# A change to a kernel

A Trainium2 kernel in raw Bass. Each change is traced through the code before it is run; then its result is given, and at the end why.

## The inputs

From the reference program:

~~~python
kernel_name = 'mk_conv_preact_d4_conv_nhwc256_r4_08f536'
~~~

The reference program's inputs, by name, type and shape:

~~~text
x: float32 [8, 16, 16, 64]
L0_conv_weight: float32 [144, 16, 16]
L0_conv_bias: float32 [16, 16]
L0_conv_gamma: float32 [16]
L0_conv_beta: float32 [16]
L0_conv_alpha: float32 [1]
L1_conv_Wq: float32 [64, 64]
L1_conv_Wk: float32 [64, 64]
L1_conv_Wv: float32 [64, 64]
L1_conv_w_lr: float32 [64]
L1_conv_w_forget: float32 [64]
L1_conv_w_eta: float32 [64]
L1_conv_w1_0: float32 [64, 128]
L1_conv_w2_0: float32 [128, 64]
L1_conv_w1_1: float32 [64, 128]
L1_conv_w2_1: float32 [128, 64]
L2_conv_W_qkv: float32 [192, 64]
L3_conv_in_w: float32 [64, 192]
L3_conv_in_b: float32 [192]
L3_conv_out_w: float32 [64, 64]
L3_conv_out_b: float32 [64]
L3_conv_gamma: float32 [64]
L3_conv_beta: float32 [64]
~~~

## The kernel

This version passes the check below. Parts that the changes do not touch are left out, as marked.

~~~python
from contextlib import ExitStack
import numpy as np
import concourse.bass as bass
from concourse import mybir
F32 = mybir.dt.float32
BF16 = mybir.dt.bfloat16
ALU = mybir.AluOpType
ACT = mybir.ActivationFunctionType
AX_X = mybir.AxisListType.X
B, H, W, C = 8, 16, 16, 64
BH, J = 2, 4
HW = H * W
POS = J * HW
NT = 2 * POS
P = 128
E1 = 128
NS = H
TOK = B * W
NK = 9
PADW = H + 6
NHD = 8
BANK = 512
GEPS = 1e-5
GC = 0.044715
GS = float(np.sqrt(2.0 / np.pi))
EXP_PARTS = ((0, 4), (4, NK))
NORM_BANK = (7, 7, 5)
UP_BANKS = ((0, 1, 3, 7), (0, 1, 2, 3))
POOL_SET = {"zero": 1, "inv512": 2, "xpad": 3, "bd": 5, "kv": 7, "scan": 11}
ROWS_HIDDEN = (0, 2)
GRAD_SCALE = 2.0 / (W * C)
MAX_LR = 0.1
CONST_COLS = {}
def _const_layout():
    at = 0
    for name, width in (("ident", P), ("pair_half", P), ("sum16", P), ("ones64", P), ("dup64", P),
                        ("center", C), ("center_t", P), ("half_sel", 2 * P), ("tok_sel", J * P), ("gate_scale", 2),
                        ("eps", 1), ("head_sum", 2 * 32)):
        CONST_COLS[name] = (at, at + width)
        at += width
    return at
NCONST = _const_layout()
PARAM_COLS = {}
def _param_layout():
    at = 0
    for name, width in (("conv_bias", 2), ("conv_gamma", 2), ("conv_beta", 2), ("conv_alpha", 1), ("wk", P), ("wv", P),
                        ("wq", P), ("gates", 6), ("mats_e", 2 * C), ("w1_0", E1), ("w1_1", E1), ("attn_q", P),
                        ("attn_k", P), ("attn_v", P), ("scan_w", 3 * P), ("scan_b", 3), ("out_w", P), ("out_b", 1),
                        ("ln_gamma", 1), ("ln_beta", 1)):
        PARAM_COLS[name] = (at, at + width)
        at += width
    return at
NPARAM = _param_layout()
def conv_attn_scan_kernel(nc, xs_d, band_d, const_d, param_d, out_d):
    ctx = ExitStack()
    with ctx:
        def sb(name, shape):
            return ctx.enter_context(nc.sbuf_tensor(name, shape, F32))
        sems = {}
        def sem(name):
            if name not in sems:
                sems[name] = ctx.enter_context(nc.semaphore(name))
            return sems[name]
        ps = ctx.enter_context(nc.psum_tensor("ps", [P, 8, BANK], F32))
        psf = ps[:, :, :].rearrange("p b n -> p (b n)")
        const = sb("const_sb", [P, NCONST])
        param = sb("param_sb", [P, NPARAM])
        def cst(name, rows=P):
            a, b = CONST_COLS[name]
            return const[0:rows, a:b]
        def par(name):
            a, b = PARAM_COLS[name]
            return param[:, a:b]
        ident = cst("ident")
        def carve(arena):
            at = [0]
            def take(*dims):
                n = int(np.prod(dims))
                flat = arena[:, at[0]:at[0] + n]
                at[0] += n
                if len(dims) == 1:
                    return flat
                names = "abc"[:len(dims)]
                return flat.rearrange(f"p ({' '.join(names)}) -> p {' '.join(names)}", **dict(zip(names, dims)))
            return take
        arena_conv = sb("arena_conv", [P, 1536 + 1056 + 2048])
        arena_mem = sb("arena_mem", [P, 3 * 512 * 3 + 512 * 6])
        arena_att = sb("arena_att", [P, 2 * J * PADW * PADW + 2 * POS + NK * P + 2 * P])
        conv_cols, mem_cols, att_cols = carve(arena_conv), carve(arena_mem), carve(arena_att)
        xs = sb("xs_sb", [P, 2, BANK])
# ... lines 91 to 103 left out
        xc = sb("xc", [P, POS])
        xn = sb("xn", [P, POS])
        nst = sb("nst", [P, J, 6])
        nmv = sb("nmv", [P, J, 2])
# ... lines 108 to 159 left out
        aq = kraw
        kpad = att_cols(J, PADW, PADW)
        vpad = att_cols(J, PADW, PADW)
        prod2 = att_cols(2, POS)
        mx = att_cols(P)
        att = att_cols(NK, P)
        rs = att_cols(P)
        attx = (qraw, qt)
        ex = silu_ex[:, 0:NK * P]
        acc = hf
        prod = (prod2[:, 0], prod2[:, 1], uf[:, 0:POS], uf[:, POS:2 * POS])
        def momentum(m, pairs=slice(0, J)):
            return ps[:, pairs, P * m:P * m + P]
        def by_pair(buf):
            return buf.rearrange("p (j n) -> p j n", n=P)
        th1 = ps[:, 4, P:2 * P]
        def acc_half(i):
            return slice(i * POS // 2, (i + 1) * POS // 2)
        ROW = W * (H + 1)
# ... lines 179 to 200 left out
        NWC = 4
        def seq_w(buf, lo, hi):
            return buf[:, :].rearrange("p (b w s) -> p b s w", w=W, s=H + 1)[:, lo:hi, 1:H + 1, :]
        def seq_b(buf, n):
            return buf[:, :].rearrange("p (w h s) -> p s h w", w=W, h=H)[:, 1 + 2 * n:3 + 2 * n]
        def seqs_b(buf, wc):
            n = W // NWC * H * (B + 1)
            return buf[:, wc * n:(wc + 1) * n]
        def bhw(ap, n=B):
            return ap.rearrange("p (b h w) -> p b h w", b=n, h=H)
        def shifted(buf, n):
            dy, dx = 3 * (n // 3), 3 * (n % 3)
            return buf[:, :, dy:dy + H, dx:dx + W]
        block = ctx.enter_context(nc.Block())
        @block.sync
        def _(sp):
            sp.dma_start(xs[:, :, :], xs_d).then_inc(sem("x_in"), 16)
            sp.dma_start(const[:, :], const_d).then_inc(sem("const_in"), 16)
            sp.dma_start(band[:, :], band_d).then_inc(sem("band_in"), 16)
            sp.dma_start(param[:, :], param_d).then_inc(sem("param_in"), 16)
            for q, half_ready in enumerate(("xo_ready", "xo_last")):
                sp.wait_ge(sem(half_ready), 1)
                sp.dma_start(out_d[:, q, :, :], xo[:, q, :, :]).then_inc(sem("out_done"), 16)
            sp.wait_ge(sem("out_done"), 32)
        @block.gpsimd
        def _(pool):
# ... lines 227 to 230 left out
            pool.memset(v_neg[:, :], 0.0).then_inc(sem("pool_set"), 1)
            pool.memset(kpad[:, :, :, :], 0.0).then_inc(sem("pool_set"), 1)
            pool.memset(vpad[:, :, :, :], 0.0).then_inc(sem("pool_set"), 1)
            pool.wait_ge(sem("coef_ready"), 1)
            pool.sem_inc(sem("pool_past"), 1)
            with pool.Fori(0, NS) as t:
                def kept_hidden(m, new):
                    pool.wait_ge(sem(new), t + 1)
                    pool.sem_inc(sem("pool_past"), 1)
                    pool.tensor_tensor(qe[:, m, :].rearrange("p (b d) -> p b d", b=8),
                                       we[:, m, :].rearrange("p (b d) -> p b d", b=8),
                                       keep_e[:, bass.ts(t, 8)].unsqueeze(2).broadcast_to([P, 8, C]),
                                       ALU.mult).then_inc(sem("kept_" + new), 1)
                def kept_channels(kept, w, new, count):
                    pool.wait_ge(sem(new), count)
                    pool.sem_inc(sem("pool_past"), 1)
                    pool.tensor_tensor(by_pair(kept), by_pair(w), keep_d[:, bass.ts(t, J)].unsqueeze(2).broadcast_to([P, J, E1]),
                                       ALU.mult).then_inc(sem("kept_" + new), 1)
                def slope_factor(i, squared, ready, done):
                    pool.wait_ge(sem(squared), t + 1)
                    pool.sem_inc(sem("pool_past"), 1)
                    pool.tensor_scalar(z_e[:, i, :], z_sq[:, i, :], 6.0 * GC * GS, 2.0 * GS, ALU.mult, ALU.add).then_inc(sem("pool_link"), 1)
                    pool.wait_ge(sem(ready), t + 1)
                    pool.wait_ge(sem("pool_link"), 5 * t + 2 * i + 1)
                    pool.tensor_tensor(z_f[:, i, :], z_e[:, i, :], act_u[:, i, :], ALU.mult).then_inc(sem("pool_link"), 1)
                    pool.wait_ge(sem("pool_link"), 5 * t + 2 * i + 2)
                    pool.sem_inc(sem("pool_past"), 1)
                    pool.tensor_scalar(z_g[:, i, :], z_f[:, i, :], 1.0, -1.0, ALU.mult, ALU.add).then_inc(sem(done), 1)
                slope_factor(0, "z0_sq", "u0_ready", "factor0")
                slope_factor(1, "z1_sq", "u1_ready", "factor1")
                pool.wait_ge(sem("tanh0"), t + 1)
                pool.sem_inc(sem("pool_past"), 1)
                pool.tensor_scalar(z_t0[:, 1, :], z_t0[:, 0, :], 1.0, -1.0, ALU.mult, ALU.add).then_inc(sem("pool_link"), 1)
                pool.wait_ge(sem("factor0"), t + 1)
                pool.wait_ge(sem("pool_link"), 5 * t + 5)
                pool.tensor_tensor(z_p[:, 0, :], z_t0[:, 1, :], z_g[:, 0, :], ALU.mult).then_inc(sem("slope0"), 1)
                kept_channels(q10, w10, "w10_new", t + 1)
                kept_hidden(0, "w20_new")
                kept_channels(qe[:, 1, :], w11, "w11_new", t + 1)
                kept_hidden(2, "w21_new")
            def separators(buf, length):
                pool.memset(buf[:, :].rearrange("p (n s) -> p n s", s=length + 1)[:, :, 0], 0.0).then_inc(sem("pool_set"), 1)
            pool.wait_ge(sem("hf_done"), 2)
            separators(lam, H)
            separators(inp, H)
            for n in range(1, NK, 2):
                pool.wait_ge(sem("pv_ready"), n + 1)
                if n > 1:
                    pool.wait_ge(sem("odd_sum"), n // 2)
                pool.tensor_tensor(prod[0], prod[0], prod[1 + n // 2 % 2], ALU.add).then_inc(sem("odd_sum"), 1)
            pool.wait_ge(sem("pv_ready"), NK + 1)
            pool.tensor_tensor(xc[:, acc_half(0)], acc[:, acc_half(0)], xc[:, acc_half(0)], ALU.add).then_inc(sem("x3_ready"), 1)
            pool.wait_ge(sem("pv_ready"), NK + 2)
            separators(lam_b, B)
            separators(inp_b, B)
            def scan_input(n):
                pool.wait_ge(sem("silu"), n + 1)
                pool.wait_ge(sem("lam_ready"), 2 * n + 2)
                pool.tensor_tensor(seq_w(inp, 2 * n, 2 * n + 2), bhw(rest)[:, 2 * n:2 * n + 2], bhw(silu)[:, 2 * n:2 * n + 2],
                                   ALU.mult).then_inc(sem("inp_ready"), 1)
            def both_along_h(n):
                cols = slice(2 * n * ROW, 2 * (n + 1) * ROW)
                pool.wait_ge(sem("scan_w"), n + 1)
                pool.tensor_tensor(sw[:, cols], sw[:, cols], rw[:, cols], ALU.add).then_inc(sem("pool_sum"), 1)
            for n in range(3):
                scan_input(n)
            both_along_h(0)
            scan_input(3)
            for n in range(1, 4):
                both_along_h(n)
            for wc in range(NWC - 2):
                pool.wait_ge(sem("scan_b"), wc + 1)
                pool.tensor_tensor(seqs_b(fb, wc), seqs_b(fb, wc), seqs_b(rb, wc), ALU.add).then_inc(sem("pool_sum"), 1)
# ... lines 304 to 306 left out
        def _(act):
# ... lines 308 to 322 left out
            for n in (1, 0):
                if n == 0:
                    act.wait_ge(sem("bn_part"), 2)
                act.activation(xc[:, n * BANK:(n + 1) * BANK], ps[:, 2 + n, :], ACT.Copy).then_inc(sem("x1_ready"), 1)
            act.wait_ge(sem("nvar"), 1)
            act.activation(nsm[:, 2, :], nsm[:, 1, :], ACT.Sqrt, bias=cst("eps")).then_inc(sem("nstd"), 1)
            act.preload_act_table_set("gelu_apprx_tanh_and_others")
            act.wait_ge(sem("gate_done"), 1)
            act.activation(gates[:, :], psf[0:6, 0:POS], ACT.Tanh, scale=0.5).then_inc(sem("gate_sig"), 1)
            act.wait_ge(sem("kq_done"), 1)
            act.activation(sq[:, :, :], ps[:, 2:4, :], ACT.Square).then_inc(sem("kq_sq"), 1)
            act.preload_act_table_set("sqrt_and_others")
            act.activation(kraw[:, :], psf[:, 2 * BANK:4 * BANK], ACT.Copy).then_inc(sem("kraw"), 1)
            act.wait_ge(sem("kq_sum"), 1)
            act.activation(k_inv[:, :], ps[:, 0, 0:2 * J * BH], ACT.Sqrt).then_inc(sem("kq_norm"), 1)
# ... lines 338 to 341 left out
            for b2 in range(BH):
                act.activation(v_neg[:, :].rearrange("p (t j g w) -> p g t j w", t=NS, j=J, g=BH)[64 * b2:64 * b2 + 64, b2],
                               psf[64 * b2:64 * b2 + 64, 6 * BANK:8 * BANK].rearrange("p (j t w) -> p t j w", j=J, t=NS),
                               ACT.Copy, scale=-1.0).then_inc(sem("v_ready"), 1)
            act.activation(qraw[:, :], psf[:, 4 * BANK:6 * BANK], ACT.Copy).then_inc(sem("qraw"), 1)
            act.wait_ge(sem("kq_sum"), 2)
            act.activation(q_inv[:, :], ps[:, 0, 2 * J * BH:4 * J * BH], ACT.Sqrt).then_inc(sem("kq_norm"), 1)
            act.preload_act_table_set("gelu_apprx_tanh_and_others")
            act.wait_ge(sem("kbd_ready"), 1)
            act.activation(k_now[:, :], k_all[:, 0:P], ACT.Copy).then_inc(sem("k_now"), 1)
            with act.Fori(0, NS) as t:
                def hidden(i, done, ready, squared):
                    act.wait_ge(sem(done), t + 1)
                    act.activation(act_u[:, i, :], ps[:, 4, P * i:P * i + P], ACT.Gelu_apprx_tanh).then_inc(sem(ready), 1)
                    act.activation(z_sq[:, i, :], ps[:, 4, P * i:P * i + P], ACT.Square).then_inc(sem(squared), 1)
                def tanh(i, out, y, th):
                    act.wait_ge(sem(y), t + 1)
                    act.activation(out, z_y[:, i, :], ACT.Tanh, scale=GS * GC).then_inc(sem(th), 1)
                def turned(bank, m, tp, cp, scale=1.0):
                    act.wait_ge(sem(tp), t + 1)
                    act.activation(we[:, 1, :] if m == 1 else wd[:, m, :], ps[:, bank, :], ACT.Copy, scale=scale).then_inc(sem(cp), 1)
                def evicted(out, bank, col, done, ready):
                    act.wait_ge(sem(done), t + 1)
                    act.activation(out, ps[:, bank, col:col + P], ACT.Copy).then_inc(sem(ready), 1)
                hidden(0, "z0_done", "u0_ready", "z0_sq")
                evicted(h1bd[:, :], 5, 0, "h1_ps", "h1_ready")
                turned(6, 1, "w11_tp", "w11_e")
                hidden(1, "z1_done", "u1_ready", "z1_sq")
                turned(7, 2, "w21_tp", "w21_d", -0.5)
                evicted(rbd[:, :], 5, 0, "h2_ps", "r_ready")
                tanh(1, th1, "y1", "tanh1")
                tanh(0, z_t0[:, 0, :], "y0", "tanh0")
                turned(6, 0, "w20_tp", "w20_d", -0.5)
                act.wait_ge(sem("lr_tp"), t + 1)
                act.activation(tok_lr[:, :, :], ps[:, 7, :].rearrange("p (s n) -> p s n", s=4), ACT.Copy,
                               scale=lrn[:, bass.ds(t, 1)]).then_inc(sem("tok_lr"), 1)
                evicted(dhbd[:, :], 4, 3 * P, "dh1_ps", "dh1_ready")
                act.wait_ge(sem("raw_tp"), t + 1)
                act.activation(tok_raw[:, 0:3, :], ps[:, 6, 0:3 * P].rearrange("p (s n) -> p s n", s=3), ACT.Copy)\
                   .then_inc(sem("tok_raw"), 1)
                evicted(dh_tok[:, :], 7, 0, "dh1_tp", "dh_tok")
                act.activation(k_now[:, :], k_all[:, bass.ds(t * P + P, P)], ACT.Copy).then_inc(sem("k_now"), 1)
            act.wait_ge(sem("wm_tp"), 1)
            act.activation(w10m[:, :], ps[:, 6, 0:E1], ACT.Copy, scale=1.0 / B).then_inc(sem("wm_ready"), 1)
            for i in range(2):
                for n in range(4):
                    act.wait_ge(sem("zf_done"), 4 * i + n + 1)
                    act.activation(uf[:, n * BANK:(n + 1) * BANK], ps[:, UP_BANKS[i][n], :], ACT.Gelu_apprx_tanh).then_inc(sem("uf_ready"), 1)
                if i == 0:
                    act.wait_ge(sem("wm_tp"), 2)
                    act.activation(w11m[:, :], ps[:, 6, 0:E1], ACT.Copy, scale=1.0 / B).then_inc(sem("wm_ready"), 1)
            act.wait_ge(sem("nvar"), 2)
            act.activation(nsm[:, 2, :], nsm[:, 1, :], ACT.Sqrt, bias=cst("eps")).then_inc(sem("nstd"), 1)
            act.wait_ge(sem("pool_set"), POOL_SET["kv"])
            act.wait_ge(sem("aqkv_done"), 3)
            act.activation(vpad[:, :, 3:3 + H, 3:3 + W], bhw(psf[:, 4 * BANK:6 * BANK], J), ACT.Copy).then_inc(sem("av_ready"), 1)
            dph_scale = float((C // NHD) ** -0.5)
            for half, (first, end) in enumerate(EXP_PARTS):
                act.wait_ge(sem("sub_ready"), half + 1)
                act.activation(ex[:, first * P:end * P], att[:, first:end, :].rearrange("p k n -> p (k n)"), ACT.Exp,
                               scale=dph_scale).then_inc(sem("exp_done"), 1)
            def spread_heads(n, slot):
                if n >= 2:
                    act.wait_ge(sem("att_tp"), n - 1)
                act.activation(attx[n % 2][:, :].rearrange("p (h d) -> p h d", d=C // NHD),
                               psf[:, 6 * BANK + slot * P:6 * BANK + (slot + 1) * P].unsqueeze(2).broadcast_to([P, P, C // NHD]),
                               ACT.Copy).then_inc(sem("attx_ready"), 1)
            for n in range(NK + 1):
                if n in (0, 4, 8):
                    act.wait_ge(sem("p_tp"), n // 4 + 1)
                spread_heads(n, n % 8)
            act.wait_ge(sem("nvar"), 3)
            act.activation(nsm[:, 2, :], nsm[:, 1, :], ACT.Sqrt, bias=cst("eps")).then_inc(sem("nstd"), 1)
            act.preload_act_table_set("sigmoid_and_others")
            act.wait_ge(sem("pool_set"), POOL_SET["scan"])
            for n in range(4):
                act.wait_ge(sem("feat_done"), 2 * n + 1)
                act.activation(seq_w(lam, 2 * n, 2 * n + 2), bhw(ps[:, n, :], 2), ACT.Sigmoid, bias=par("scan_b")[:, 0:1])\
                   .then_inc(sem("lam_ready"), 1)
                if n == 0:
                    act.wait_ge(sem("cm_ready"), 1)
                act.wait_ge(sem("feat_done"), 2 * n + 2)
                act.activation(sig_i[:, n * BANK:(n + 1) * BANK], ps[:, 4 + n, :], ACT.Sigmoid, bias=par("scan_b")[:, 1:2])\
                   .then_inc(sem("sig_ready"), 1)
                act.activation(rest[:, n * BANK:(n + 1) * BANK], ps[:, n, :], ACT.Sigmoid, scale=-1.0, bias=forget_neg[:, :])\
                   .then_inc(sem("lam_ready"), 1)
                act.activation(seq_b(lam_b, n), bhw(ps[:, n, :], 2), ACT.Sigmoid, bias=par("scan_b")[:, 0:1])\
                   .then_inc(sem("lam_b"), 1)
            for n in range(4):
                act.wait_ge(sem("inp_ready"), n + 1)
                act.activation(seq_b(inp_b, n), seq_w(inp, 2 * n, 2 * n + 2), ACT.Copy).then_inc(sem("inp_b"), 1)
            for n in range(4):
                act.wait_ge(sem("feat_done"), 8 + n + 1)
                act.activation(og[:, n * BANK:(n + 1) * BANK], ps[:, n, :], ACT.Sigmoid, bias=par("scan_b")[:, 2:3])\
                   .then_inc(sem("og_ready"), 1)
            act.preload_act_table_set("sqrt_and_others")
            def root(q):
                act.wait_ge(sem("yvar"), 2 * q + 2)
                act.activation(yv[:, q * B:(q + 1) * B], yv[:, q * B:(q + 1) * B], ACT.Sqrt, scale=1.0 / C, bias=cst("eps"))\
                   .then_inc(sem("ystd"), 1)
# ... lines 442 to 449 left out
        def _(dve):
            linked = [0]
            def link(ins):
                linked[0] += 1
                ins.then_inc(sem("dve_link"), 1)
                dve.wait_ge(sem("dve_link"), linked[0])
            dve.wait_ge(sem("gsum0"), 1)
            dve.tensor_reduce(gst[:, 0, :], ps[:, 0, :].rearrange("p (g k) -> p g k", k=2), AX_X, ALU.add)
            link(dve.tensor_reduce(gst[:, 1, :], ps[:, 1, :].rearrange("p (g k) -> p g k", k=2), AX_X, ALU.add))
            link(dve.tensor_tensor(gst[:, 2, :], gst[:, 0, :], gst[:, 0, :], ALU.mult))
            dve.tensor_tensor(gst[:, 2, :], gst[:, 1, :], gst[:, 2, :], ALU.subtract).then_inc(sem("gvar0"), 1)
            def group_cols(row):
                return gst[:, row, :].rearrange("p (b g) -> p b g", b=B).unsqueeze(3).broadcast_to([P, B, C // 2, 2])
            def inner(q):
                return xpad[:, q, :, 1:C + 1].rearrange("p b (g k) -> p b g k", k=2)
            dve.wait_ge(sem("pool_set"), POOL_SET["xpad"])
            def less_mean(q):
                return dve.tensor_tensor(inner(q), xs[:, q, :].rearrange("p (b g k) -> p b g k", b=B, k=2), group_cols(0), ALU.subtract)
            less_mean(0)
            dve.wait_ge(sem("gstd0"), 1)
            link(dve.reciprocal(gst[:, 3, :], gst[:, 3, :]))
            for q in range(2):
                if q == 1:
# ... lines 473 to 479 left out
            mean, var = cmv[:, :, 0], cmv[:, :, 1]
            link(dve.tensor_tensor(csum[:, 0, :], mean, par("conv_bias"), ALU.add))
            link(dve.tensor_tensor(csum[:, 1, :], csum[:, 0, :], csum[:, 0, :], ALU.mult))
            dve.tensor_tensor(csum[:, 1, :], csum[:, 1, :], var, ALU.add).then_inc(sem("csum"), 1)
# ... lines 484 to 487 left out
            dve.wait_ge(sem("cstd"), 1)
            link(dve.reciprocal(csm[:, 2, :], csm[:, 2, :]))
            link(dve.tensor_tensor(csm[:, 4, :], csm[:, 2, :], par("conv_gamma"), ALU.mult))
            link(dve.tensor_tensor(csm[:, 3, :], par("conv_bias"), csm[:, 0, :], ALU.subtract))
            link(dve.tensor_tensor(csm[:, 3, :], csm[:, 3, :], csm[:, 4, :], ALU.mult))
            link(dve.tensor_tensor(csm[:, 5, :], csm[:, 3, :], par("conv_beta"), ALU.add))
            dve.tensor_scalar(alpha_n[:, :], par("conv_alpha"), -1.0, None, ALU.mult)
            dve.tensor_scalar(csm[:, 6:8, :], csm[:, 4:6, :], -1.0, None, ALU.mult).then_inc(sem("caff"), 1)
            for m in range(2):
# ... lines 497 to 501 left out
            def group_norm(n):
                for j in (2, 3, 0, 1) if n == 2 else range(J):
                    if n == 2 and j == 0:
                        dve.wait_ge(sem("x3_ready"), 1)
                    src = xc
                    if n == 0:
                        if j == 0:
                            dve.wait_ge(sem("x1_tp"), 1)
                        if j == 2:
                            dve.wait_ge(sem("x1_ready"), 1)
                        src = psf[:, 2 * BANK:4 * BANK]
                    dve.bn_stats(nst[:, j, :], src[:, j * HW:(j + 1) * HW]).then_inc(sem("bn_part"), 1)
                if n == 0:
# ... lines 515 to 526 left out
                dve.wait_ge(sem("nstd"), n + 1)
                link(dve.reciprocal(nsm[:, 5, :], nsm[:, 2, :]))
                for j in range(J):
                    dve.tensor_scalar(xn[:, j * HW:(j + 1) * HW], xc[:, j * HW:(j + 1) * HW], nsm[:, 0, j:j + 1],
                                      nsm[:, 5, j:j + 1], ALU.subtract, ALU.mult).then_inc(sem("xn_ready"), 1)
            group_norm(0)
            for n, buf, done in ((0, we[:, 0, :], "w20_new"), (1, qe[:, 2, :], "kept_w21_new")):
                dve.tensor_copy(buf.rearrange("p (b d) -> p b d", b=8),
                                par("mats_e")[:, n * C:(n + 1) * C].unsqueeze(1).broadcast_to([P, 8, C])).then_inc(sem(done), 1)
            dve.tensor_copy(by_pair(w11), par("w1_1").unsqueeze(1).broadcast_to([P, J, E1])).then_inc(sem("w11_new"), 1)
            dve.tensor_copy(by_pair(w10), par("w1_0").unsqueeze(1).broadcast_to([P, J, E1])).then_inc(sem("w10_new"), 1)
            dve.wait_ge(sem("gate_sig"), 1)
            link(dve.tensor_reduce(gsum[:, :], gates[:, :].rearrange("p (n w) -> p n w", w=W), AX_X, ALU.add))
            dve.tensor_scalar(vals[:, :], gsum[:, :], cst("gate_scale", 6)[:, 0:1], cst("gate_scale", 6)[:, 1:2], ALU.mult, ALU.add)\
               .then_inc(sem("vals"), 1)
            dve.wait_ge(sem("kq_norm"), 1)
            link(dve.tensor_scalar(k_inv[:, :], k_inv[:, :], 1e-12, None, ALU.max))
            link(dve.reciprocal(k_inv[:, :], k_inv[:, :]))
            dve.tensor_copy(nrm[:, :].rearrange("p (n c) -> p n c", c=C),
                            k_inv[:, :].unsqueeze(2).broadcast_to([P, 2 * J * BH, C])).then_inc(sem("k_spread"), 1)
# ... lines 547 to 549 left out
            for b2 in range(BH):
                s = slice(64 * b2, 64 * b2 + 64)
                last = dve.tensor_tensor(kbd[:, :].rearrange("p (t j g w) -> p g t j w", t=NS, j=J, g=BH)[s, b2],
                                         kraw[s, :].rearrange("p (j t w) -> p t j w", j=J, t=NS),
                                         psf[s, 2 * BANK:4 * BANK].rearrange("p (j t w) -> p t j w", j=J, t=NS), ALU.mult)
            last.then_inc(sem("kbd_ready"), 1)
            dve.wait_ge(sem("coef_ps"), 1)
# ... lines 557 to 564 left out
            link(dve.tensor_scalar(q_inv[:, :], q_inv[:, :], 1e-12, None, ALU.max))
            link(dve.reciprocal(q_inv[:, :], q_inv[:, :]))
            dve.tensor_copy(hf[:, :].rearrange("p (n c) -> p n c", c=C),
                            q_inv[:, :].unsqueeze(2).broadcast_to([P, 2 * J * BH, C])).then_inc(sem("q_spread"), 1)
            dve.wait_ge(sem("coef_ready"), 1)
            dve.wait_ge(sem("g21"), 1)
            def updated(m, new, grad, count):
                dve.wait_ge(sem(grad), count)
                dve.wait_ge(sem("kept_" + new), count)
                dve.tensor_tensor(by_pair(w11 if m == 1 else we[:, m, :]), momentum(m), by_pair(qe[:, m, :]), ALU.add)\
                   .then_inc(sem(new), 1)
            def updated_w10(count):
                dve.wait_ge(sem("g10"), count)
                dve.wait_ge(sem("kept_w10_new"), count)
                dve.tensor_tensor(by_pair(w10), momentum(3), by_pair(q10), ALU.add).then_inc(sem("w10_new"), 1)
            with dve.Fori(0, NS) as t:
                def mom_scale(m):
                    v = momentum(m)
                    if m in ROWS_HIDDEN:
                        v = v.rearrange("p j (g d) -> p j g d", d=C)
                        eta = eta_e[:, bass.ts(t, 8)].rearrange("p (j g) -> p j g", j=J).unsqueeze(3).broadcast_to([P, J, BH, C])
                    else:
                        eta = eta_d[:, bass.ts(t, J)].unsqueeze(2).broadcast_to([P, J, E1])
                    dve.tensor_tensor(v, v, eta, ALU.mult).then_inc(sem("scaled"), 1)
                def arg(i, squared, y):
                    dve.wait_ge(sem(squared), t + 1)
                    dve.scalar_tensor_tensor(z_y[:, i, :], z_sq[:, i, :], 1.0 / GC, ps[:, 4, P * i:P * i + P], ALU.add, ALU.mult)\
                       .then_inc(sem(y), 1)
# ... lines 593 to 614 left out
            dve.wait_ge(sem("inv_tp"), 2)
            dve.tensor_tensor(qt[:, :], qraw[:, :], psf[:, 4 * BANK:6 * BANK], ALU.mult).then_inc(sem("qt_ready"), 1)
            dve.wait_ge(sem("w20_new"), NS + 1)
            link(dve.tensor_reduce(wms[:, 0, :], we[:, 0, :].rearrange("p (b d) -> p d b", b=8), AX_X, ALU.add))
            dve.tensor_scalar(wme[:, 0, :], wms[:, 0, :], 1.0 / B, None, ALU.mult).then_inc(sem("wm_sum"), 1)
            dve.wait_ge(sem("w21_new"), NS + 1)
            link(dve.tensor_reduce(wms[:, 2, :], we[:, 2, :].rearrange("p (b d) -> p d b", b=8), AX_X, ALU.add))
            dve.tensor_scalar(wme[:, 2, :], wms[:, 2, :], 1.0 / B, None, ALU.mult).then_inc(sem("wm_sum"), 1)
            dve.wait_ge(sem("hf_done"), 1)
            dve.tensor_tensor(hf[:, :], psf[:, 4 * BANK:6 * BANK], qt[:, :], ALU.add).then_inc(sem("hf_ready"), 1)
            dve.wait_ge(sem("hf_ready"), 1)
            link(dve.tensor_tensor(xh[:, :], xc[:, :], hf[:, :], ALU.add))
            dve.wait_ge(sem("hf_done"), 2)
            link(dve.tensor_tensor(xc[:, :], psf[:, 6 * BANK:8 * BANK], xh[:, :], ALU.add))
            group_norm(1)
            dve.tensor_scalar(wout[0:C, :], par("out_w")[0:C, 0:C], par("ln_gamma")[0:C], None, ALU.mult).then_inc(sem("wout"), 1)
            dve.wait_ge(sem("pool_set"), POOL_SET["kv"] - 1)
            dve.wait_ge(sem("aqkv_done"), 1)
            dve.tensor_copy(kpad[:, :, 3:3 + H, 3:3 + W], bhw(psf[:, 2 * BANK:4 * BANK], J)).then_inc(sem("ak_ready"), 1)
            dve.wait_ge(sem("ak_ready"), 1)
            dve.wait_ge(sem("aqkv_done"), 2)
            def gate_chunk(wc):
                n = W // NWC
                dve.wait_ge(sem("og_ready"), 4)
                dve.wait_ge(sem("sum_done"), wc + 1)
                dve.tensor_tensor(bhw(tot)[:, :, :, wc * n:(wc + 1) * n],
                                  ps[:, 4 + wc, :].rearrange("p (b w h) -> p b h w", b=B, w=n),
                                  bhw(og[:, :])[:, :, :, wc * n:(wc + 1) * n], ALU.mult).then_inc(sem("tot_ready"), 1)
            for n in range(NK):
                if n >= 4:
                    dve.wait_ge(sem("qk_sum"), n - 3)
                dve.tensor_tensor(bhw(prod[n % 4], J), bhw(psf[:, 0:2 * BANK], J), shifted(kpad, n), ALU.mult).then_inc(sem("qk_dve"), 1)
            scores = psf[:, 2 * BANK:2 * BANK + NK * P].rearrange("p (k n) -> p k n", k=NK)
            dve.wait_ge(sem("qk_sum"), NK)
            link(dve.tensor_reduce(mx[:, :], scores.rearrange("p k n -> p n k"), AX_X, ALU.max))
            for first, end in EXP_PARTS:
                dve.tensor_tensor(att[:, first:end, :], scores[:, first:end, :],
                                  mx[:, :].unsqueeze(1).broadcast_to([P, end - first, P]), ALU.subtract).then_inc(sem("sub_ready"), 1)
            dve.wait_ge(sem("av_ready"), 1)
            def att_cols_of(n):
                return psf[:, n % 3 * 2 * BANK:(n % 3 + 1) * 2 * BANK]
            def times_v(n):
                dve.wait_ge(sem("att_tp"), n + 1)
                if n >= 5 and n % 2:
                    dve.wait_ge(sem("odd_sum"), n // 2 - 1)
                if n >= 6 and n % 2 == 0:
                    dve.wait_ge(sem("even_sum"), n // 2 - 2)
                out = prod[1 + n // 2 % 2] if n % 2 else acc if n == 2 else prod[3] if n else prod[0]
                dve.tensor_tensor(bhw(out, J), bhw(att_cols_of(n), J), shifted(vpad, n), ALU.mult).then_inc(sem("pv_ready"), 1)
            def add_even(n):
                dve.wait_ge(sem("pv_ready"), n + 1)
                if n > 4:
                    dve.wait_ge(sem("even_sum"), n // 2 - 2)
                dve.tensor_tensor(acc[:, :], acc[:, :], prod[3], ALU.add).then_inc(sem("even_sum"), 1)
            for n in range(NK):
                times_v(n)
                if n == 1:
                    dve.wait_ge(sem("exp_done"), 2)
                    link(dve.tensor_reduce(rs[:, :], ex.rearrange("p (k n) -> p n k", k=NK), AX_X, ALU.add))
                    dve.reciprocal(rs[:, :], rs[:, :]).then_inc(sem("att_ready"), 1)
                if n in (5, 7):
                    add_even(n - 1)
            add_even(NK - 1)
            dve.wait_ge(sem("even_sum"), 3)
            dve.wait_ge(sem("odd_sum"), NK // 2)
            link(dve.tensor_tensor(acc[:, :], acc[:, :], prod[0], ALU.add))
            dve.wait_ge(sem("att_tp"), NK + 1)
            for half in (acc_half(0), acc_half(1)):
                dve.tensor_tensor(acc[:, half], acc[:, half], att_cols_of(NK)[:, half], ALU.mult).then_inc(sem("pv_ready"), 1)
            dve.wait_ge(sem("pv_ready"), NK + 2)
            link(dve.tensor_tensor(xc[:, acc_half(1)], acc[:, acc_half(1)], xc[:, acc_half(1)], ALU.add))
            group_norm(2)
            dve.wait_ge(sem("xrow_tp"), 1)
            dve.tensor_scalar(forget_neg[:, :], par("scan_b")[:, 0:1], -1.0, None, ALU.mult)
            dve.tensor_copy(cm[:, 0:C], cst("center"))
            dve.tensor_copy(cm[:, C:2 * C], ps[:, 4, 0:C])
            dve.tensor_copy(bout[:, :], ps[:, 4, C:2 * C]).then_inc(sem("cm_ready"), 1)
            dve.wait_ge(sem("cm_ready"), 1)
            dve.tensor_tensor(xrow[:, :, :, :].rearrange("p q j (g c) -> p (q j g) c", c=C),
                              psf[:, 6 * BANK:8 * BANK].rearrange("p (n c) -> p n c", c=C),
                              bout[:, :].unsqueeze(1).broadcast_to([P, 16, C]), ALU.add).then_inc(sem("xrow_ready"), 1)
            def silu_chunk(n):
                cols = slice(n * BANK, (n + 1) * BANK)
                dve.wait_ge(sem("sig_ready"), n + 1)
                dve.scalar_tensor_tensor(silu[:, cols], ps[:, 4 + n, :], par("scan_b")[:, 1:2], sig_i[:, cols], ALU.add, ALU.mult)\
                   .then_inc(sem("silu"), 1)
            def scan_along_h(n):
                rows = slice(2 * n * ROW, 2 * (n + 1) * ROW)
                dve.wait_ge(sem("lam_ready"), 2 * n + 1)
                dve.wait_ge(sem("inp_ready"), n + 1)
                dve.tensor_tensor_scan(sw[:, rows], lam[:, rows], inp[:, rows], 0.0, ALU.mult, ALU.add)
                dve.tensor_tensor_scan(rw[:, rows][:, ::-1], lam[:, rows][:, ::-1], inp[:, rows][:, ::-1], 0.0, ALU.mult, ALU.add)\
                   .then_inc(sem("scan_w"), 1)
# ... lines 708 to 723 left out
            for q in range(2):
                for n in (2 * q, 2 * q + 1):
                    dve.wait_ge(sem("ysq"), n + 1)
                    dve.tensor_reduce(yv[:, 4 * n:4 * n + 4], ysq[:, n * 4 * C:(n + 1) * 4 * C].rearrange("p (i c) -> p i c", c=C),
                                      AX_X, ALU.add).then_inc(sem("yvar"), 1)
                dve.wait_ge(sem("ystd"), q + 1)
                link(dve.reciprocal(yv[:, q * B:(q + 1) * B], yv[:, q * B:(q + 1) * B]))
                o = xo[:, q, :, :].rearrange("p j (g c) -> p g j c", g=BH)
                pr = psf[:, 2 * q * BANK:(2 * q + 2) * BANK].rearrange("p (g j s c) -> p s g j c", g=BH, j=J, s=2)[:, 1]
                rstd = yv[:, q * B:(q + 1) * B].rearrange("p (g j) -> p g j", g=BH).unsqueeze(3).broadcast_to([P, BH, J, C])
                dve.tensor_tensor(o, pr, rstd, ALU.mult).then_inc(sem("scaled_out"), 1)
# ... lines 735 to 737 left out
        def _(pe):
            def keep_warm(bank, n):
                for _ in range(n):
                    pe.matmul(ps[:, bank, :], zero_bf[:, 0:P], zero_bf[:, :], start=True, stop=True)
            def fill(bank, col, n, times=1):
                for _ in range(times):
                    pe.matmul(ps[:, bank, col:col + n], zero_bf[:, 0:P], zero_bf[:, 0:n], start=True, stop=True, skip_group_check=True)
# ... lines 745 to 770 left out
            for q in range(2):
                pe.wait_ge(sem("x1_rows"), q + 1)
                for j in range(J):
                    col = 2 * BANK + j * HW + q * P
                    mm = pe.transpose(psf[:, col:col + P], xs[:, q, j * P:(j + 1) * P], ident)
            mm.then_inc(sem("x1_tp"), 1)
            keep_warm(0, 8)
            def norm_group(n):
                pe.wait_ge(sem("npart"), n + 1)
                pe.matmul(ps[:, NORM_BANK[n], 0:2 * J], cst("pair_half"), nsm[:, 6:8, :].rearrange("p s j -> p (s j)"), start=True, stop=True)\
                  .then_inc(sem("ngroup"), 1)
# ... lines 782 to 784 left out
            def normalised(n, half):
                pe.wait_ge(sem("xn_ready"), n * J + (half + 1) * J // 2)
            def project(bank, w, src, norm=None):
                for n in range(2):
                    if norm is not None:
                        normalised(norm, n)
                    mm = pe.matmul(ps[:, bank + n, :], w, src[:, n * BANK:(n + 1) * BANK], start=True, stop=True)
                return mm
# ... lines 793 to 795 left out
            mm.then_inc(sem("gate_done"), 1)
            project(2, par("wk"), xn).then_inc(sem("kq_done"), 1)
            project(4, par("wq"), xn).then_inc(sem("kq_done"), 1)
            pe.wait_ge(sem("gate_sig"), 1)
            def square_sums(col, rows=range(2 * J)):
                for i in rows:
                    mm = pe.matmul(ps[:, 0, col + BH * i:col + BH * i + BH], sq[:, i // J, (i % J) * P:(i % J + 1) * P],
                                   cst("ones64")[:, 0:P:64], start=True, stop=True)
                return mm
            def turn_all(at, src):
                for i in range(2 * J):
                    mm = pe.transpose(psf[:, at * BANK + i * P:at * BANK + (i + 1) * P], src[:, i * P:(i + 1) * P], ident)
                return mm
            pe.wait_ge(sem("kq_sq"), 1)
            square_sums(0).then_inc(sem("kq_sum"), 1)
            project(6, par("wv"), xn).then_inc(sem("v_done"), 1)
            pe.wait_ge(sem("kraw"), 1)
            pe.wait_ge(sem("k_spread"), 1)
# ... lines 814 to 840 left out
            with pe.Fori(0, NS) as t:
                def by_halves(bank, col, w, x):
                    for j in range(J):
                        for h in range(2):
                            mm = pe.matmul(ps[64 * h:64 * h + 64, bank, col + 32 * j:col + 32 * j + 32],
                                           w[:, P * j + 64 * h:P * j + 64 * h + 64], x[:, 32 * j:32 * j + 32], start=True, stop=True)
                    return mm
                def by_image(bank, col, w, x):
                    for j in range(J):
                        for g in range(BH):
                            n = 32 * j + W * g
                            mm = pe.matmul(ps[64 * g:64 * g + 64, bank, col + n:col + n + W], w[:, P * j + 64 * g:P * j + 64 * g + 64],
                                           x[:, n:n + W], start=False, stop=True, skip_group_check=True)
                    return mm
                def plus(bank, col, x, start):
                    pe.matmul(ps[:, bank, col:col + P], ident, x, start=start, stop=False, skip_group_check=True)
                def turn(bank, col, x):
                    return pe.transpose(ps[:, bank, col:col + P], x, ident)
                def turn_weights(bank, w):
                    for j in range(J):
                        mm = turn(bank, P * j, w[:, P * j:P * j + P])
                    return mm
                def gradient(m, left, right):
                    for j in range(J):
                        mm = pe.matmul(ps[:, j, P * m:P * m + P], left[32 * j:32 * j + 32, :], right[32 * j:32 * j + 32, :],
                                       start=False, stop=False, skip_group_check=True)
                    return mm
# ... lines 868 to 920 left out
            def mean_of_images(w):
                for j in range(J):
                    mm = pe.matmul(ps[:, 6, 0:E1], cst("dup64"), w[:, j * E1:(j + 1) * E1], start=(j == 0), stop=(j == J - 1))
                return mm
# ... lines 925 to 929 left out
            def up(w, src, i):
                for n in range(4):
                    bh, half = n // 2, n % 2
                    if i:
                        pe.wait_ge(sem("uf_ready"), 4 * i)
                    pe.matmul(ps[:, UP_BANKS[i][n], :], w[64 * bh:64 * bh + 64, :], src[64 * bh:64 * bh + 64, half * BANK:(half + 1) * BANK],
                              start=True, stop=True).then_inc(sem("zf_done"), 1)
            def down(w, bank, i):
                for n in range(4):
                    bh, half = n // 2, n % 2
                    pe.wait_ge(sem("uf_ready"), 4 * i + n + 1)
                    mm = pe.matmul(ps[64 * bh:64 * bh + 64, bank + half, :], w, uf[:, n * BANK:(n + 1) * BANK], start=True, stop=True)
                mm.then_inc(sem("hf_done"), 1)
            pe.wait_ge(sem("w11_new"), NS + 1)
            pe.wait_ge(sem("w20_new"), NS + 1)
            pe.wait_ge(sem("w21_new"), NS + 1)
            up(w10m, qt, 0)
            mean_of_images(w11).then_inc(sem("wm_tp"), 1)
            pe.wait_ge(sem("wm_sum"), 1)
            down(wme[:, 0, :], 4, 0)
            pe.wait_ge(sem("wm_sum"), 2)
            pe.wait_ge(sem("wm_ready"), 2)
            keep_warm(7, 5)
            pe.wait_ge(sem("hf_ready"), 1)
            up(w11m, hf, 1)
            down(wme[:, 2, :], 6, 1)
            keep_warm(0, 14)
            norm_group(1)
            keep_warm(0, 5)
            project(2, par("attn_k"), xn, 1).then_inc(sem("aqkv_done"), 1)
            project(0, par("attn_q"), xn).then_inc(sem("aqkv_done"), 1)
            project(4, par("attn_v"), xn).then_inc(sem("aqkv_done"), 1)
            for n in range(NK):
                if n == NK - 1:
                    pe.wait_ge(sem("av_ready"), 1)
                pe.wait_ge(sem("qk_dve"), n + 1)
                for half in range(2):
                    for i in range(J):
                        mm = pe.matmul(psf[32 * i:32 * i + 32, 2 * BANK + n * P:2 * BANK + (n + 1) * P],
                                       cst("head_sum")[:, 32 * half:32 * half + 32], prod[n % 4][:, (2 * i + half) * P:(2 * i + half + 1) * P],
                                       start=(half == 0), stop=(half == 1))
                mm.then_inc(sem("qk_sum"), 1)
            def turn_probs(slot, src):
                return pe.transpose(psf[:, 6 * BANK + slot * P:6 * BANK + (slot + 1) * P], src, ident)
            keep_warm(6, 7)
            for half, (first, end) in enumerate(EXP_PARTS):
                pe.wait_ge(sem("exp_done"), half + 1)
                for n in range(first, min(end, 8)):
                    mm = turn_probs(n, ex[:, n * P:(n + 1) * P])
                mm.then_inc(sem("p_tp"), 1)
            for n in range(NK + 1):
                if n >= 3:
                    pe.wait_ge(sem("pv_ready"), n - 2)
                pe.wait_ge(sem("attx_ready"), n + 1)
                turn_all(n % 3 * 2, attx[n % 2]).then_inc(sem("att_tp"), 1)
                if n == 4:
                    pe.wait_ge(sem("att_ready"), 1)
                    turn_probs(0, ex[:, 8 * P:9 * P])
                    turn_probs(1, rs[:, :]).then_inc(sem("p_tp"), 1)
            pe.wait_ge(sem("pv_ready"), NK)
            keep_warm(6, 16)
            pe.wait_ge(sem("x3_ready"), 1)
            keep_warm(6, 8)
            norm_group(2)
            for q in range(2):
                for j in range(J):
                    col = 6 * BANK + (q * J + j) * P
                    pe.transpose(psf[:, col:col + P], xc[:, j * HW + q * P:j * HW + (q + 1) * P], ident)
            pe.wait_ge(sem("wout"), 1)
            pe.matmul(ps[:, 4, 0:C], cst("center_t", C), wout[0:C, :], start=True, stop=True)
            pe.matmul(ps[:, 4, C:2 * C], par("ln_beta")[0:C].broadcast_to([C, P]), par("out_w")[0:C, 0:C], start=True, stop=False)
            pe.matmul(ps[:, 4, C:2 * C], par("out_b")[0:C].broadcast_to([C, P]), cst("ident", C)[:, 0:C], start=False, stop=True)\
              .then_inc(sem("xrow_tp"), 1)
            keep_warm(0, 5)
            def feature(f, n, bank):
                bh, half = n // 2, n % 2
                pe.matmul(ps[:, bank, :], par("scan_w")[64 * bh:64 * bh + 64, f * P:(f + 1) * P],
                          xn[64 * bh:64 * bh + 64, half * BANK:(half + 1) * BANK], start=True, stop=True).then_inc(sem("feat_done"), 1)
            for n in range(4):
                if n < 2:
                    normalised(2, n)
                feature(0, n, n)
                if n == 0:
# ... lines 1013 to 1027 left out
            for bp in range(B // 2):
                pe.wait_ge(sem("pool_sum"), bp + 1)
                for wc in range(NWC):
                    pe.matmul(ps[:, 4 + wc, bp * BANK // 4:(bp + 1) * BANK // 4], ident,
                              sw[:, :].rearrange("p (b w s) -> p b w s", b=B, w=W)[:, 2 * bp:2 * bp + 2, wc * n:(wc + 1) * n, 1:],
                              start=False, stop=False)
            for wc in range(NWC):
                if wc < NWC - 2:
                    pe.wait_ge(sem("pool_sum"), B // 2 + wc + 1)
                else:
                    pe.wait_ge(sem("sb_ready"), wc - (NWC - 2) + 1)
                pe.matmul(ps[:, 4 + wc, :], ident, seqs_b(fb, wc).rearrange("p (n s) -> p s n", s=B + 1)[:, 1:, :],
                          start=False, stop=True).then_inc(sem("sum_done"), 1)
            pe.wait_ge(sem("og_ready"), 4)
            pe.wait_ge(sem("tot_ready"), NWC)
            for q in range(2):
                for b in range(B):
                    i = q * B + b
                    mm = pe.matmul(psf[:, i * P:(i + 1) * P], tot[:, (2 * b + q) * P:(2 * b + q + 1) * P], cm[:, :], start=True, stop=True)
                    if b % 4 == 3:
                        mm.then_inc(sem("out_mm"), 1)
def _constants():
    c = np.zeros((P, NCONST), np.float32)
    def put(name, value):
        a, b = CONST_COLS[name]
        v = np.asarray(value, np.float32).reshape(-1, b - a)
        c[:v.shape[0], a:b] = v
    i = np.arange(P)
    put("ident", np.eye(P))
    put("pair_half", 0.5 * (i[:, None] // 2 == i[None] // 2))
    put("sum16", (i[:, None] // 16 == i[None] // 16) / 16.0)
# ... lines 1059 to 1081 left out
def _block_diag(m):
    out = np.zeros((2 * m.shape[0], 2 * m.shape[1]), np.float32)
    out[:m.shape[0], :m.shape[1]] = m
    out[m.shape[0]:, m.shape[1]:] = m
    return out
def kernel(x, L0_conv_weight, L0_conv_bias, L0_conv_gamma, L0_conv_beta, L0_conv_alpha, L1_conv_Wq, L1_conv_Wk, L1_conv_Wv,
# ... lines 1088 to 1099 left out
    def put(name, value):
        a, b = PARAM_COLS[name]
        blk[:, a:b] = np.asarray(value).reshape(P, b - a)
    def rows16(v):
        return np.repeat(np.asarray(v).reshape(2, 8), 16, axis=1).T
    def twice(m):
        return np.concatenate([np.asarray(m)] * 2, axis=0)
# ... lines 1107 to 1131 left out
    args = [nc.dram_tensor(n, a.shape, F32, kind="ExternalInput").ap() for n, a in arrays.items()]
    out = nc.dram_tensor("out", (P, 2, J, P), F32, kind="ExternalOutput").ap()
# ... lines 1134 to 1138 left out
~~~

## The check

Each version is built for the chip and then run in the instruction-level simulator with its race detector on. The run must end, and the outputs must be finite and agree with the reference within bounds. A version can fail by a data race, a semaphore race, a deadlock, NaN or inf, wrong values, a read of memory that it has not written, or a refusal by the build. The simulator fills memory that was never written with NaN and refuses most reads of bytes that still belong to an earlier tile.

## Change 1, to the kernel above

~~~diff
--- before.py
+++ after.py
@@ -26,6 +26,8 @@
 EXP_PARTS = ((0, 4), (4, NK))
 NORM_BANK = (7, 7, 5)
 UP_BANKS = ((0, 1, 3, 7), (0, 1, 2, 3))
+POOL_QK = (3, 7)
+DVE_QK = (0, 1, 2, 4, 5, 6, 8)
 POOL_SET = {"zero": 1, "inv512": 2, "xpad": 3, "bd": 5, "kv": 7, "scan": 11}
 ROWS_HIDDEN = (0, 2)
 GRAD_SCALE = 2.0 / (W * C)
@@ -273,6 +275,12 @@
             pool.wait_ge(sem("hf_done"), 2)
             separators(lam, H)
             separators(inp, H)
+            for n in POOL_QK:
+                pool.wait_ge(sem("k_padded"), 1)
+                pool.wait_ge(sem("q_sbuf"), 1)
+                if n > 3:
+                    pool.wait_ge(sem("qk_sum"), n - 3)
+                pool.tensor_tensor(bhw(prod[3], J), bhw(attx[0], J), shifted(kpad, n), ALU.mult).then_inc(sem("qk_pool"), 1)
             for n in range(1, NK, 2):
                 pool.wait_ge(sem("pv_ready"), n + 1)
                 if n > 1:
@@ -393,6 +401,8 @@
             act.wait_ge(sem("nvar"), 2)
             act.activation(nsm[:, 2, :], nsm[:, 1, :], ACT.Sqrt, bias=cst("eps")).then_inc(sem("nstd"), 1)
             act.wait_ge(sem("pool_set"), POOL_SET["kv"])
+            act.wait_ge(sem("aqkv_done"), 2)
+            act.activation(attx[0][:, :], psf[:, 0:2 * BANK], ACT.Copy).then_inc(sem("q_sbuf"), 1)
             act.wait_ge(sem("aqkv_done"), 3)
             act.activation(vpad[:, :, 3:3 + H, 3:3 + W], bhw(psf[:, 4 * BANK:6 * BANK], J), ACT.Copy).then_inc(sem("av_ready"), 1)
             dph_scale = float((C // NHD) ** -0.5)
@@ -640,7 +650,7 @@
                 dve.tensor_tensor(bhw(tot)[:, :, :, wc * n:(wc + 1) * n],
                                   ps[:, 4 + wc, :].rearrange("p (b w h) -> p b h w", b=B, w=n),
                                   bhw(og[:, :])[:, :, :, wc * n:(wc + 1) * n], ALU.mult).then_inc(sem("tot_ready"), 1)
-            for n in range(NK):
+            for n in DVE_QK:
                 if n >= 4:
                     dve.wait_ge(sem("qk_sum"), n - 3)
                 dve.tensor_tensor(bhw(prod[n % 4], J), bhw(psf[:, 0:2 * BANK], J), shifted(kpad, n), ALU.mult).then_inc(sem("qk_dve"), 1)
@@ -668,10 +678,9 @@
                 dve.tensor_tensor(acc[:, :], acc[:, :], prod[3], ALU.add).then_inc(sem("even_sum"), 1)
             for n in range(NK):
                 times_v(n)
-                if n == 1:
-                    dve.wait_ge(sem("exp_done"), 2)
-                    link(dve.tensor_reduce(rs[:, :], ex.rearrange("p (k n) -> p n k", k=NK), AX_X, ALU.add))
-                    dve.reciprocal(rs[:, :], rs[:, :]).then_inc(sem("att_ready"), 1)
+                if n == 4:
+                    dve.wait_ge(sem("p_total"), 1)
+                    dve.reciprocal(rs[:, :], psf[:, 6 * BANK + P:6 * BANK + 2 * P]).then_inc(sem("att_ready"), 1)
                 if n in (5, 7):
                     add_even(n - 1)
             add_even(NK - 1)
@@ -962,7 +971,10 @@
             for n in range(NK):
                 if n == NK - 1:
                     pe.wait_ge(sem("av_ready"), 1)
-                pe.wait_ge(sem("qk_dve"), n + 1)
+                if n in POOL_QK:
+                    pe.wait_ge(sem("qk_pool"), POOL_QK.index(n) + 1)
+                else:
+                    pe.wait_ge(sem("qk_dve"), DVE_QK.index(n) + 1)
                 for half in range(2):
                     for i in range(J):
                         mm = pe.matmul(psf[32 * i:32 * i + 32, 2 * BANK + n * P:2 * BANK + (n + 1) * P],
@@ -982,7 +994,12 @@
                     pe.wait_ge(sem("pv_ready"), n - 2)
                 pe.wait_ge(sem("attx_ready"), n + 1)
                 turn_all(n % 3 * 2, attx[n % 2]).then_inc(sem("att_tp"), 1)
-                if n == 4:
+                if n == 3:
+                    for k in range(NK):
+                        mm = pe.matmul(psf[:, 6 * BANK + P:6 * BANK + 2 * P], ident, ex[:, k * P:(k + 1) * P],
+                                       start=(k == 0), stop=(k == NK - 1))
+                    mm.then_inc(sem("p_total"), 1)
+                if n == 6:
                     pe.wait_ge(sem("att_ready"), 1)
                     turn_probs(0, ex[:, 8 * P:9 * P])
                     turn_probs(1, rs[:, :]).then_inc(sem("p_tp"), 1)
~~~

### Trace

1. The diff, hunk by hunk.
   - Constants: `POOL_QK = (3, 7)` and `DVE_QK = (0, 1, 2, 4, 5, 6, 8)`.
   - Pool: two new products into `prod[3]` from `attx[0]` and `kpad`. They wait on `k_padded`, `q_sbuf` and `qk_sum`, and increment `qk_pool`.
   - ACT: copies PSUM banks 0-1 into `attx[0]` (`qraw`) and increments `q_sbuf`.
   - DVE: the score loop runs over `DVE_QK`.
   - DVE: the reduce of `ex` goes. The reciprocal now reads `psf[:, 6*BANK+P : 6*BANK+2*P]` after `p_total`, at n = 4.
   - PE: score waits are split between `qk_pool` and `qk_dve`.
   - PE: nine matmuls at n = 3 into bank 6 columns 128-255 increment `p_total`. The `rs` transpose moves to n = 6.

2. Constants. The tuples together hold 0..8 once each. `POOL_QK.index(3)+1` = 1 and `index(7)+1` = 2. For DVE, n = 0, 1, 2 give counts 1, 2, 3; n = 4, 5, 6 give 4, 5, 6; n = 8 gives 7. These agree with seven DVE increments and two Pool increments.

3. Pool operands. `prod[3]` is `uf[:, POS:2*POS]`, `attx[0]` is `qraw`, and `kpad` is an `att_cols` slice; all are SBUF. GpSimd may not touch PSUM, and none of these is PSUM. Each has POS = 1024 elements seen as J x 16 x 16, so the shapes match.

4. Pool product buffer. For n = 3 the earlier content of `uf` was read by `down`, whose completion is `hf_done` 2, and Pool waited `hf_done` 2. DVE uses `prod[n % 4]`: slots 0, 1, 2, 0, 1, 2, 0, never slot 3. For n = 7 Pool waits `qk_sum` >= 4, which means the matmuls of n = 3 have completed. The slot rotation closes.

5. Pool waits, each with its producer. `q_sbuf` has the new ACT line. `qk_sum` has the PE line. `k_padded` needs a producer before the first product:
   `dve.tensor_copy(kpad[:, :, 3:3 + H, 3:3 + W], ...).then_inc(sem("ak_ready"), 1)`.
   The increment is to `ak_ready`, followed by `dve.wait_ge(sem("ak_ready"), 1)`. The diff neither renames this nor adds an increment. `sem(name)` makes a fresh semaphore for each new string, so `k_padded` is a different semaphore from `ak_ready`. The zero fill of `kpad` increments `pool_set`. Could a left-out line increment it? The lines that write `kpad` are printed, and the DVE code from its copy through the score loop is printed without a gap. Omitted lines are said to be untouched, and no printed line of the old program waits on that name. On the printed text `k_padded` stays at 0.

6. Consequence by hand. Pool passes `hf_done` 2, runs `separators(lam, H)` and `separators(inp, H)`, then stops at `pool.wait_ge(sem("k_padded"), 1)`.
   DVE issues n = 0, 1, 2; `qk_dve` reaches 3. PE does n = 0, 1, 2; `qk_sum` reaches 3. PE at n = 3 waits `qk_pool` >= 1, which stays 0.
   DVE continues: n = 4 needs `qk_sum` 1, n = 5 needs 2, n = 6 needs 3, all met. At n = 8 it needs 5 and stops.
   ACT passes the `vpad` copy and stops at `sub_ready` 1, which DVE would give only after `qk_sum` 9. SP waits on `xo_ready`. Every engine is waiting, with nothing in flight to raise `k_padded`.

7. ACT copy of q. `qraw` was last read by the DVE multiplication into `qt`, before the `hf` chain. ACT has since waited `nvar` 2, which depends on the norm after that chain, so the overwrite is ordered.
   Does the source collide? ACT reads banks 0-1 after `aqkv_done` >= 2. DVE also waits `aqkv_done` >= 2 and then reads `psf[:, 0:2 * BANK]` for n = 0. No wait separates the two reads. The Trainium skill's PSUM page says that ACT and DVE in one bank and quadrant at once raise `PSUM_COLLISION`, reads against reads included. The older code orders just such a pair with `bn_part` and `x1_ready` around banks 2-3. This is a real second fault. Whether two reads overlap in time, or are reported by the detector, depends on the schedule and the tool, and the printed lines do not settle it.

8. Softmax total. At n = 3 PE has passed `attx_ready` 4, so ACT has read slots 0-3 of bank 6. Columns 128-255 are slot 1, already consumed. Nine matmuls with `ident` sum `ex` over k, with start only at k = 0 and stop at k = 8; `exp_done` 2 was waited for earlier on PE. Output width 128 fits one bank.
   DVE reads it after `p_total` 1. ACT meanwhile handles slots 4-7 of bank 7, and n = 8 waits `p_tp` 3. At n = 6 PE waits `att_ready` 1 before writing slots 0 and 1, so DVE has finished reading bank 6.

9. Does the moved reciprocal form a cycle of its own? DVE reaches it after `times_v(4)`, needing `att_tp` 5. PE at n = 4 needs `pv_ready` 2 and `attx_ready` 5, both available without `att_ready`. At n = 6 PE first needs `pv_ready` 4, then `att_ready`, which DVE gives without needing n = 6. ACT's n = 7 needs `att_tp` 6, and n = 8 needs `att_tp` 7 and the `p_tp` increment made at PE's n = 6. No cycle arises here. The removed reduce took the `exp_done` wait with it, but `p_total` is ordered after PE's own `exp_done` 2 wait.

10. Weighing. Two faults stand: the unsatisfied `k_padded` wait, which stops every schedule, and the unordered ACT/DVE reads of banks 0-1, which can meet earlier in time but need an overlap that the checker reports. The certain one ranks first: the forecast is a hang, with Pool on `k_padded`, PE on `qk_pool` and DVE on `qk_sum`. The bank conflict is the main alternative.

Verdict before the run: it deadlocks (chance of passing: 3 in 100).

### Result

The version failed with a data race.

~~~text
PsumBankConflict: PSUM bank conflict (core 0): Activation READ(ps) and the earlier DVE READ(ps) both use PSUM bank 0, partitions 0-31, and nothing orders them: the earlier instruction is DVE instruction #309 and engine Activation is only synchronized with DVE instructions through #304.
Prior Instruction I-628 : DVE TensorTensor out=[dt.float32@uf_set:[[2048, 128], [1, 1024]]] in=[dt.float32@ps_set:[[4096, 128], [1, 1024]], dt.float32@arena_att_set+6:[[7328, 128], [484, 4], [22, 16], [1, 16]]] op=AluOpType.mult  update:S[qk_dve]++1
Current Instruction I-309 : ACT Activation wait:S[aqkv_done]>=2 out=[dt.float32@qraw_set:[[1024, 128], [1, 1024]]] in=[dt.float32@ps_set:[[4096, 128], [1, 1024]], 0, 1, 0] func=ActivationFunctionType.Copy  update:S[q_sbuf]++1
~~~

## Trying a fix

Step 7 found it: I-309 is the `q_sbuf` copy into `qraw`; I-628, DVE instruction #309, is the `prod[2]` product, offset +6 marking n = 2. DVE must wait for `q_sbuf`. Step 5's hang, hidden behind it, needs Pool on `ak_ready`.

~~~diff
--- before.py
+++ after.py
@@ -277,5 +277,5 @@
             separators(inp, H)
             for n in POOL_QK:
-                pool.wait_ge(sem("k_padded"), 1)
+                pool.wait_ge(sem("ak_ready"), 1)
                 pool.wait_ge(sem("q_sbuf"), 1)
                 if n > 3:
@@ -644,4 +644,5 @@
             dve.wait_ge(sem("ak_ready"), 1)
             dve.wait_ge(sem("aqkv_done"), 2)
+            dve.wait_ge(sem("q_sbuf"), 1)
             def gate_chunk(wc):
                 n = W // NWC
~~~

All seven DVE products now follow ACT's copy of banks 0-1, and ACT needs nothing from those products to reach it, so no cycle appears. Pool takes `ak_ready`, which DVE raises before waiting for `q_sbuf`. With both waits met, the score counts close at nine. The remaining risk is the moved softmax total in bank 6 and buffer aliases in left-out lines; the printed waits order the former. Chance of passing: 88 in 100.

The patched version passed the check.

The run confirms that no conflict and no hang remains with both waits in place; the patched version was not run on a chip. The patch cures the fault: the two reads of banks 0-1 now come one after the other. It gives up their overlap, since all seven DVE score products wait for the copy. Neither hunk was tested alone, so the `ak_ready` hunk is not proven by itself. The Pool products and the new softmax total stay.

## Why change 1 failed

Two engines that use one PSUM bank and quadrant need an order between them, two reads included; the rule is in the Trainium skill's PSUM page. A shared wait on PE orders each reader after the write, but not the readers against each other. Before the change ACT did not read the attention q there; DVE alone read it.

A run on a chip would go wrong when the reads overlap: the page reports error 1004 and wrong data for a ScalarE read against a VectorE read.

The second fault has its own rule: a wait needs an increment of the semaphore of that very name.

The trace in hindsight. Step 7 found the pair of reads, with the n = 0 product where the message names the one of n = 2, but left it open: "Whether two reads overlap in time, or are reported by the detector, depends on the schedule and the tool". The check has a race detector, and its message rests on missing order, "nothing orders them". Step 10 then ranked the hang first because it "stops every schedule", though it said that the other fault "can meet earlier in time".

Step 6 itself shows that order: DVE issues n = 0, 1, 2, and ACT gets past its copy to stop at `sub_ready`, all before the engines come to rest. Both unordered reads therefore execute on the way to the hang, so the race is met first.

Step 5 holds on the printed lines. The patched version has neither fault: Pool waits for `ak_ready`, and DVE waits for `q_sbuf` before its score products. Steps 8 and 9 hold too; the moved softmax total needed no repair.

To carry over. When a change makes two engines use one PSUM bank and quadrant, by reads or writes, check that waits order the one access after the other, directly or through other engines; a shared wait on the producer does not order two readers. If both accesses execute before a later hang can settle, forecast the race first.
